# PSUM home of the second modulation columns, PE order around the second projection, gate/up product order, and decode placement on the Vector engine

A Trainium2 kernel in raw Bass, reviewed for correctness before it was run.

## The reference

~~~python
import numpy as np
import jax
import jax.numpy as jnp
def _softmax(x, axis=-1):
    return jax.nn.softmax(x, axis=axis)
def _gelu(x):
    return jax.nn.gelu(x, approximate=True)
def _silu(x):
    return jax.nn.silu(x)
def _sigmoid(x):
    return jax.nn.sigmoid(x)
def _layernorm(x, axis=-1, eps=1e-05):
    m = jnp.mean(x, axis=axis, keepdims=True)
    v = jnp.var(x, axis=axis, keepdims=True)
    return (x - m) / jnp.sqrt(v + eps)
def _scatter_add(tgt, idx, src, axis=0):
    return tgt.at[idx].add(src)
def _segment_sum(src, seg, n):
    return jax.ops.segment_sum(src, seg, n)
kernel_name = 'mk_adaln_d1_jaxref_r8_cd9d0f'
def setup_inputs(seed: int=0):
    np.random.seed(seed)
    _w = jnp.asarray
    def _L0_attn_setup():
        import jax, jax.numpy as jnp
        import numpy as np
        B, T, D_MODEL = (4, 512, 256)
        D_LATENT = 64
        D_COMP = 32
        THETA = 10000.0
        LN_EPS = 1e-05
        def _rope_tables(seq_len: int, dim: int):
            inv_freq = 1.0 / THETA ** (jnp.arange(0, dim, 2, dtype=jnp.float32) / dim)
            freqs = jnp.arange(seq_len, dtype=jnp.float32)[:, None] * inv_freq[None, :]
            cos = jnp.concatenate([jnp.cos(freqs), jnp.cos(freqs)], axis=-1)
            sin = jnp.concatenate([jnp.sin(freqs), jnp.sin(freqs)], axis=-1)
            return (cos, sin)
        def _rotate_half(x):
            x1, x2 = jnp.split(x, 2, axis=-1)
            return jnp.concatenate([-x2, x1], axis=-1)
        key = jax.random.key(seed)
        ks = jax.random.split(key, 8)
        s = 0.02
        return {'x': jax.random.normal(ks[0], (B, T, D_MODEL), dtype=jnp.float32), 'W_to_kv': jax.random.normal(ks[1], (D_LATENT, D_MODEL), dtype=jnp.float32) * s, 'W_compress': jax.random.normal(ks[2], (D_COMP, D_LATENT), dtype=jnp.float32) * s, 'ln_gamma': jnp.ones((D_COMP,), dtype=jnp.float32), 'ln_beta': jnp.zeros((D_COMP,), dtype=jnp.float32), 'W_q_comp': jax.random.normal(ks[3], (D_COMP, D_COMP), dtype=jnp.float32) * s, 'W_kv_comp': jax.random.normal(ks[4], (2 * D_COMP, D_COMP), dtype=jnp.float32) * s, 'W_comp2lat': jax.random.normal(ks[5], (D_LATENT, D_COMP), dtype=jnp.float32) * s, 'W_out_res': jnp.zeros((D_MODEL, D_LATENT), dtype=jnp.float32), 'b_out_res': jnp.zeros((D_MODEL,), dtype=jnp.float32)}
    _L0_attn_in = _L0_attn_setup()
    def _L0_ffn_setup():
        import jax, jax.numpy as jnp
        import numpy as np
        BLOCK_SIZE = 32
        HIDDEN_SIZE = 256
        MLP_DIM = 2048
        NVFP4_LUT = jnp.array([0.0, 0.5, 1.0, 1.5, 2.0, 3.0, 4.0, 6.0, 0.0, -0.5, -1.0, -1.5, -2.0, -3.0, -4.0, -6.0], dtype=jnp.float32)
        def dequant_nvfp4(W_packed, scales, block=BLOCK_SIZE):
            N = W_packed.shape[0]
            low = W_packed & 15
            high = W_packed >> 4 & 15
            idx = jnp.stack([low, high], axis=-1).reshape(N, -1)
            vals = NVFP4_LUT[idx]
            K = vals.shape[1]
            vals = vals.reshape(N, K // block, block) * scales[:, :, None]
            return vals.reshape(N, K)
        key = jax.random.key(seed)
        ks = jax.random.split(key, 7)
        x = jax.random.normal(ks[0], (4, 32, HIDDEN_SIZE), dtype=jnp.float32)
        gate_W_packed = jax.random.randint(ks[1], (MLP_DIM, HIDDEN_SIZE // 2), 0, 32, dtype=jnp.int32)
        gate_scales = jax.random.uniform(ks[2], (MLP_DIM, HIDDEN_SIZE // BLOCK_SIZE), dtype=jnp.float32) * 0.1 + 0.001
        up_W_packed = jax.random.randint(ks[3], (MLP_DIM, HIDDEN_SIZE // 2), 0, 32, dtype=jnp.int32)
        up_scales = jax.random.uniform(ks[4], (MLP_DIM, HIDDEN_SIZE // BLOCK_SIZE), dtype=jnp.float32) * 0.1 + 0.001
        down_W_packed = jax.random.randint(ks[5], (HIDDEN_SIZE, MLP_DIM // 2), 0, 32, dtype=jnp.int32)
        down_scales = jax.random.uniform(ks[6], (HIDDEN_SIZE, MLP_DIM // BLOCK_SIZE), dtype=jnp.float32) * 0.1 + 0.001
        return {'x': x, 'gate_W_packed': gate_W_packed, 'gate_scales': gate_scales, 'up_W_packed': up_W_packed, 'up_scales': up_scales, 'down_W_packed': down_W_packed, 'down_scales': down_scales}
    _L0_ffn_in = _L0_ffn_setup()
    _L0_c = _w((lambda *s: np.random.randn(*s).astype(np.float32) * 0.05)(1, 256))
    _L0_wmod = _w((lambda *s: np.random.randn(*s).astype(np.float32) * 0.05)(256, 6 * 256) * 256 ** (-0.5))
    _d = {'L0_attn_x': _L0_attn_in['x'], 'L0_attn_W_to_kv': _L0_attn_in['W_to_kv'], 'L0_attn_W_compress': _L0_attn_in['W_compress'], 'L0_attn_ln_gamma': _L0_attn_in['ln_gamma'], 'L0_attn_ln_beta': _L0_attn_in['ln_beta'], 'L0_attn_W_q_comp': _L0_attn_in['W_q_comp'], 'L0_attn_W_kv_comp': _L0_attn_in['W_kv_comp'], 'L0_attn_W_comp2lat': _L0_attn_in['W_comp2lat'], 'L0_attn_W_out_res': _L0_attn_in['W_out_res'], 'L0_attn_b_out_res': _L0_attn_in['b_out_res'], 'L0_ffn_gate_W_packed': _L0_ffn_in['gate_W_packed'], 'L0_ffn_gate_scales': _L0_ffn_in['gate_scales'], 'L0_ffn_up_W_packed': _L0_ffn_in['up_W_packed'], 'L0_ffn_up_scales': _L0_ffn_in['up_scales'], 'L0_ffn_down_W_packed': _L0_ffn_in['down_W_packed'], 'L0_ffn_down_scales': _L0_ffn_in['down_scales'], 'L0_c': _L0_c, 'L0_wmod': _L0_wmod}
    _x0 = _d['L0_attn_x']
    _d['L0_attn_x'] = jax.random.normal(jax.random.fold_in(jax.random.key(seed), 1), (1, 1024, 256), dtype=_x0.dtype)
    del _x0
    return _d
def reference(L0_attn_x, L0_attn_W_to_kv, L0_attn_W_compress, L0_attn_ln_gamma, L0_attn_ln_beta, L0_attn_W_q_comp, L0_attn_W_kv_comp, L0_attn_W_comp2lat, L0_attn_W_out_res, L0_attn_b_out_res, L0_ffn_gate_W_packed, L0_ffn_gate_scales, L0_ffn_up_W_packed, L0_ffn_up_scales, L0_ffn_down_W_packed, L0_ffn_down_scales, L0_c, L0_wmod):
    def _L0_attn_ref(x, W_to_kv, W_compress, ln_gamma, ln_beta, W_q_comp, W_kv_comp, W_comp2lat, W_out_res, b_out_res):
        import jax, jax.numpy as jnp
        import numpy as np
        B, T, D_MODEL = (4, 512, 256)
        D_LATENT = 64
        D_COMP = 32
        THETA = 10000.0
        LN_EPS = 1e-05
        def _rope_tables(seq_len: int, dim: int):
            inv_freq = 1.0 / THETA ** (jnp.arange(0, dim, 2, dtype=jnp.float32) / dim)
            freqs = jnp.arange(seq_len, dtype=jnp.float32)[:, None] * inv_freq[None, :]
            cos = jnp.concatenate([jnp.cos(freqs), jnp.cos(freqs)], axis=-1)
            sin = jnp.concatenate([jnp.sin(freqs), jnp.sin(freqs)], axis=-1)
            return (cos, sin)
        def _rotate_half(x):
            x1, x2 = jnp.split(x, 2, axis=-1)
            return jnp.concatenate([-x2, x1], axis=-1)
        Bx, Tx, _ = x.shape
        dc = W_compress.shape[0]
        kv_latent = x @ W_to_kv.T
        c = kv_latent @ W_compress.T
        mu = jnp.mean(c, axis=-1, keepdims=True)
        var = jnp.mean((c - mu) ** 2, axis=-1, keepdims=True)
        ch = (c - mu) * jax.lax.rsqrt(var + LN_EPS) * ln_gamma + ln_beta
        q = ch @ W_q_comp.T
        kv = ch @ W_kv_comp.T
        k, v = jnp.split(kv, 2, axis=-1)
        cos, sin = _rope_tables(Tx, dc)
        q = q * cos + _rotate_half(q) * sin
        k = k * cos + _rotate_half(k) * sin
        scale = 1.0 / jnp.sqrt(jnp.float32(dc))
        scores = jnp.einsum('btd,bsd->bts', q, k) * scale
        causal = jnp.tril(jnp.ones((Tx, Tx), dtype=bool))
        scores = jnp.where(causal[None], scores, jnp.float32(-1e+30))
        attn = jax.nn.softmax(scores, axis=-1)
        o = jnp.einsum('bts,bsd->btd', attn, v)
        z = o @ W_comp2lat.T
        out = z @ W_to_kv + z @ W_out_res.T + b_out_res
        return out
    def _L0_ffn_ref(x, gate_W_packed, gate_scales, up_W_packed, up_scales, down_W_packed, down_scales):
        import jax, jax.numpy as jnp
        import numpy as np
        BLOCK_SIZE = 32
        HIDDEN_SIZE = 256
        MLP_DIM = 2048
        NVFP4_LUT = jnp.array([0.0, 0.5, 1.0, 1.5, 2.0, 3.0, 4.0, 6.0, 0.0, -0.5, -1.0, -1.5, -2.0, -3.0, -4.0, -6.0], dtype=jnp.float32)
        def dequant_nvfp4(W_packed, scales, block=BLOCK_SIZE):
            N = W_packed.shape[0]
            low = W_packed & 15
            high = W_packed >> 4 & 15
            idx = jnp.stack([low, high], axis=-1).reshape(N, -1)
            vals = NVFP4_LUT[idx]
            K = vals.shape[1]
            vals = vals.reshape(N, K // block, block) * scales[:, :, None]
            return vals.reshape(N, K)
        B, S, H = x.shape
        xt = x.reshape(B * S, H)
        Wg = dequant_nvfp4(gate_W_packed, gate_scales)
        Wu = dequant_nvfp4(up_W_packed, up_scales)
        Wd = dequant_nvfp4(down_W_packed, down_scales)
        gate = jnp.einsum('th,nh->tn', xt, Wg)
        up = jnp.einsum('th,nh->tn', xt, Wu)
        gelu = jnp.tanh(0.7978845608028654 * (gate + 0.044715 * gate ** 3)) * gate * 0.5 + gate * 0.5
        inter = gelu * up
        out = jnp.einsum('tn,hn->th', inter, Wd)
        return out.reshape(B, S, H)
    x = L0_attn_x
    mod = (_silu(L0_c) @ L0_wmod).reshape(L0_c.shape[0], 6, 1, -1)
    sa, ca, ga, sb, cb, gb = (mod[:, 0], mod[:, 1], mod[:, 2], mod[:, 3], mod[:, 4], mod[:, 5])
    ga = (2 * (ga >= 0) - 1) * jnp.maximum(jnp.abs(ga), 0.25)
    gb = (2 * (gb >= 0) - 1) * jnp.maximum(jnp.abs(gb), 0.25)
    h = _layernorm(x, axis=-1) * (1 + ca) + sa
    x = x + ga * _L0_attn_ref(h, L0_attn_W_to_kv, L0_attn_W_compress, L0_attn_ln_gamma, L0_attn_ln_beta, L0_attn_W_q_comp, L0_attn_W_kv_comp, L0_attn_W_comp2lat, L0_attn_W_out_res, L0_attn_b_out_res)
    h = _layernorm(x, axis=-1) * (1 + cb) + sb
    x = x + gb * _L0_ffn_ref(h, L0_ffn_gate_W_packed, L0_ffn_gate_scales, L0_ffn_up_W_packed, L0_ffn_up_scales, L0_ffn_down_W_packed, L0_ffn_down_scales)
    return x
_drawn_inputs = setup_inputs
def setup_inputs(seed=0):
    import zlib
    import numpy as np
    out = dict(_drawn_inputs(seed))
    spreads = {'L0_attn_ln_gamma': (1.0, 0.6),
     'L0_attn_ln_beta': (0.0, 0.8),
     'L0_attn_W_out_res': (0.0, 0.8),
     'L0_attn_b_out_res': (0.0, 0.267)}
    factors = {'L0_attn_W_to_kv': 8.0,
     'L0_attn_W_compress': 8.0,
     'L0_attn_W_q_comp': 8.0,
     'L0_attn_W_kv_comp': 8.0,
     'L0_attn_W_comp2lat': 8.0}
    for name, (base, spread) in spreads.items():
        noise = np.random.default_rng([zlib.crc32(name.encode()), seed]).standard_normal(out[name].shape)
        drawn = base * np.exp(spread * noise) if base else spread * noise
        out[name] = jnp.asarray(drawn.astype(out[name].dtype))
    for name, factor in factors.items():
        out[name] = (out[name] * factor).astype(out[name].dtype)
    return out
~~~

## The kernel before

This version passed the check below.

Parts that the change does not touch are left out, as marked.

~~~python
from contextlib import ExitStack
import numpy as np
import concourse.bass as bass
from concourse import mybir
from concourse.alu_op_type import AluOpType as ALU
ACT = mybir.ActivationFunctionType
AX_X = mybir.AxisListType.X
F32 = mybir.dt.float32
F32R = mybir.dt.float32r
F16 = mybir.dt.float16
BF16 = mybir.dt.bfloat16
I32 = mybir.dt.int32
P = 128
T, D = 1024, 256
DLAT, DC = 64, 32
FF = 2048
TILES = T // P
HALF = 512
HT = HALF // P
KT = D // P
GROUPS = FF // (2 * P)
UNITS = 2 * GROUPS
WORDS = 3 * 2 * P
BLOCK = 32
REP = BLOCK // 2
EPS = 1e-5
SCALE = float(1.0 / np.sqrt(np.float32(DC)))
RSQRT_SEED = float(0x5F3759DF)
FP16_BIAS = 2.0 ** 14
C_ID, C_SELQ, C_SELK, C_MASK, C_MASKT, C_QM = 0, P, 2 * P, 3 * P, 4 * P, 5 * P
C_KM, C_OM, C_WM, C_N = C_QM + 1, C_QM + 2, C_QM + 3, C_QM + 4
A_KV, A_OUT, A_LAT, A_CMP, A_N = 0, D, 2 * D, 2 * D + 4 * DC, 2 * D + 5 * DC
QK = 3 * DC
OW = D + 2
B_QK, B_V, B_GAMMA, B_BETA, B_N = 0, 4 * DC, 5 * DC, 5 * DC + 1, 5 * DC + 2
SA, CA, GA, SB, CB, GB = range(6)
M_SA, M_CA, M_SB, M_CB, M_N = 0, 2, 4, 6, 8
RING = 3
N_LN1, N_LNC, N_LN2 = 0, 2, 4
DECODE_STEPS = 7
EARLY = 2
POOL_UNITS = 2 * (GROUPS - 1)
STEPS_AT_START = 11
H0_BLOCK = 4
H1_UNIT = 12
def build_block(nc, x, wmod, c_col, attn64, attn32, b_out, consts, rope, packed, scales, out):
    with ExitStack() as ctx:
        def sb(name, shape, dt=F32):
            return ctx.enter_context(nc.sbuf_tensor(name, shape, dt))
        def sem(name):
            return ctx.enter_context(nc.semaphore(name))
        ps = ctx.enter_context(nc.psum_tensor("ps", [P, 8, 512], F32))
        MODA_B, GA_B, WC_B, WO_B = 4, 5, 6, 7
        GATE, UP, Y = 0, 1, 2
# ... lines 55 to 67 left out
        silu = sb("silu", [P, KT])
        mods = sb("mods", [P, M_N])
        ga_t = sb("ga_t", [P, 2, D])
        ga_b = sb("ga_b", [P, D])
# ... lines 72 to 76 left out
        WOS = sb("WOS", [P, OW], F32R)
# ... lines 78 to 94 left out
        QS = sb("QS", [P, 2, HALF], F32R)
        KS = sb("KS", [P, T], F32R)
        VS = sb("VS", [P, TILES, 2, P], F32R)
# ... lines 98 to 100 left out
        PF = sb("PF", [P, RING, HALF])
        PH = sb("PH", [P, RING, HALF], F32R)
        PL = sb("PL", [P, RING, HALF], F32R)
        o_hi = sb("o_hi", [P, HALF], F32R)
        OS = sb("OS", [P, HALF], F32R)
        H = sb("H", [P, 2, 2, 2, HALF], F32R)
        dec_a = sb("dec_a", [P, WORDS], I32)
        dec_b = sb("dec_b", [P, WORDS], I32)
        WS = sb("WS", [P, 2, 2, 2, 3, 2 * P], F32R)
# ... lines 110 to 113 left out
        IS = sb("IS", [P, 2, 2, HALF], F32R)
# ... lines 115 to 138 left out
        gab_ready = sem("gab_ready")
        modb_ready = sem("modb_ready")
        var_ready = [sem(f"var_ready{k}") for k in range(6)]
        rstd_ready = [sem(f"rstd_ready{k}") for k in range(6)]
        x1n_ready = sem("x1n_ready")
        x2n_ready = sem("x2n_ready")
        t1_done = sem("t1_done")
        t1_ready = sem("t1_ready")
        t2_done = sem("t2_done")
        c_done = sem("c_done")
# ... lines 149 to 175 left out
        h_hi = sem("h_hi")
        h_lo = sem("h_lo")
        dec_done = sem("dec_done")
        wgu_hi, wgu_lo, wd_hi, wd_lo = sem("wgu_hi"), sem("wgu_lo"), sem("wd_hi"), sem("wd_lo")
# ... lines 180 to 193 left out
        def low_maker(k):
            pool = k >= HT and k % 2
            return p_lo[pool], len([j for j in range(k + 1) if (j >= HT and j % 2) == pool])
        def probs_low(engine, h, first, last):
            for b, k in blocks(h)[first:last]:
                c0 = first_col(h, b)
                engine.wait_ge(p_full, k + 1)
# ... lines 201 to 211 left out
        def v_views(h):
            v_ps = bank(4 * h + 1, HT * DC).rearrange("p (j d) -> p j d", j=HT).unsqueeze(2).to_broadcast([P, HT, 3, DC])
            return v_ps, [VS[:, HT * h:HT * (h + 1), a, 0:QK].rearrange("p j (r d) -> p j r d", r=3) for a in range(2)]
        def inter_low(engine, n, b, later=True):
            engine.wait_ge(inter_done, n + 1)
            engine.wait_ge(i_hi, n + 1)
# ... lines 218 to 221 left out
        def unit_banks(n):
            return (Y, Y + 1) if isinstance(n, int) and n == 1 else (GATE, UP)
        block = ctx.enter_context(nc.Block())
        @block.sync
# ... lines 226 to 242 left out
        def _(act):
# ... lines 244 to 249 left out
            def norm1_out(h):
# ... lines 251 to 253 left out
                for k in range(KT) if h else (0,):
                    act.activation(xnT[:, k, :], bank(4 * h + k), ACT.Copy).then_inc(t1_ready, 1)
            def qk_high(h):
                act.wait_ge(sel_done, h + 1)
# ... lines 258 to 265 left out
            def max_rows(h):
                act.wait_ge(m_done, h + 1)
                act.activation(QS[QK:P, h, :], bank(4 * h + 3, HALF, QK, P), ACT.Copy, scale=1.0 / DC).then_inc(m_ready, 1)
            def exps(h, first, last):
                for b, k in blocks(h)[first:last]:
                    c0 = first_col(h, b)
                    act.wait_ge(st_done, k + 1)
# ... lines 273 to 283 left out
            def stage_h0():
                act.wait_ge(t2_done, 1)
                act.wait_ge(modb_ready, 2)
                for e in range(2):
                    if e == 1:
# ... lines 289 to 291 left out
            def stage_h1(e):
                act.wait_ge(t2_done, 2)
                act.wait_ge(h_lo, 2)
                act.activation(hfull[:, e, :], bank(4 + e), ACT.Identity, bias=mods[:, M_SB + e:M_SB + e + 1],
                               scale=mods[:, M_CB + e:M_CB + e + 1]).then_inc(h_full, 1)
                act.wait_ge(h_full, 2 + e + 1)
                act.activation(H[:, 1, 0, e, :], hfull[:, e, :], ACT.Copy).then_inc(h_hi, 1)
            def split_gu(G, g, static=True):
                if static and G < GROUPS:
                    act.wait_ge(dec_done, G + 1)
                if not static or G >= 2:
                    act.wait_ge(up_done, 2 * G - 2)
                par = G % 2 if static else g[1]
                src = wgroup(g if static else g[0])
                act.activation(WS[:, par, 0, :, 0:2, :], src[:, :, 0:2, :], ACT.Copy).then_inc(wgu_hi, 1)
            def split_d(G, g, static=True):
                if not static or G >= 2:
                    act.wait_ge(down_done, 2 * G - 2)
                par = G % 2 if static else g[1]
                src = wgroup(g if static else g[0])
                act.activation(WS[:, par, 0, :, 2, :], src[:, :, 2, :], ACT.Copy).then_inc(wd_hi, 1)
            def gelu(n, b, later=True):
                act.wait_ge(gate_done, n + 1)
                if later:
                    act.wait_ge(inter_done, n - 1)
                act.activation(gel[:, b, :], bank(unit_banks(n)[0]), ACT.Gelu_apprx_tanh).then_inc(gelu_done, 1)
            def inter_hi(n, b, later=True):
                act.wait_ge(inter_done, n + 1)
                if later:
# ... lines 321 to 342 left out
            for n in range(UNITS + 2):
                G = n // 2 + 1
                if n % 2 == 0 and G > 1:
                    split_gu(G, G % GROUPS)
                gelu(n, n % 2, n >= 2)
                if n == 0:
                    out_high(1)
                inter_hi(n, n % 2, n >= 2)
                if n % 2 and G > 1:
                    split_d(G, G % GROUPS)
                if n in (H1_UNIT, H1_UNIT + 1):
# ... lines 354 to 368 left out
        def _(pool):
            pool.memset(idle[:], 0.0).then_inc(idle_ready, 1)
            for q, (dst, value) in enumerate(((power[:], -0.5), (KS[QK:P, :].bitcast(F32), 1.0),
                                              (VS[:, :, 0, QK:P].bitcast(F32), 1.0), (VS[:, :, 1, QK:P].bitcast(F32), 0.0),
                                              (WOS[:, D:OW].bitcast(F32), 0.0),
                                              (WOS[QK:P, D:D + 1].bitcast(F32), 2.0 / DC))):
                if q:
                    pool.wait_ge(ones_ready, q)
                pool.memset(dst, value).then_inc(ones_ready, 1)
            pool.wait_ge(ones_ready, 6)
            def rsqrt(k):
# ... lines 380 to 398 left out
            add_bias(1)
            def low_gu(G, par, g):
                pool.wait_ge(wgu_hi, G + 1)
                pool.tensor_tensor(WS[:, par, 1, :, 0:2, :], wgroup(g)[:, :, 0:2, :],
                                   WS[:, par, 0, :, 0:2, :].bitcast(F32), ALU.subtract).then_inc(wgu_lo, 1)
            def low_d(G, par, g):
                pool.wait_ge(wd_hi, G + 1)
                pool.tensor_tensor(WS[:, par, 1, :, 2, :], wgroup(g)[:, :, 2, :],
                                   WS[:, par, 0, :, 2, :].bitcast(F32), ALU.subtract).then_inc(wd_lo, 1)
            low_gu(0, 0, 0)
            low_d(0, 0, 0)
# ... lines 410 to 414 left out
            for n in range(POOL_UNITS):
                G = n // 2 + 1
                if n % 2 == 0 and G > 1:
                    low_gu(G, G % 2, G)
                inter_low(pool, n, n % 2, n >= 2)
                if n % 2 and G > 1:
                    low_d(G, G % 2, G)
                if n == 3:
                    rsqrt(N_LN2 + 1)
            with pool.Fori(0, GROUPS // 2) as it:
                for par in range(2):
                    low_gu(2 * it + (GROUPS + par), par, 2 * it + par)
                    low_d(2 * it + (GROUPS + par), par, 2 * it + par)
        @block.vector
        def _(dve):
# ... lines 430 to 494 left out
            def split_qk(h):
                dst = (QS[0:QK, h, :], KS[0:QK, HALF * h:HALF * (h + 1)])
                for j in range(2):
                    dve.wait_ge(qk_hi, 2 * h + j + 1)
                    dve.scalar_tensor_tensor(dst[j], qk_h[0:QK, j, :].bitcast(F32), cst[0:QK, C_QM + j:C_QM + j + 1],
                                             bank(4 * h + 2 + j, HALF, 0, QK), ALU.mult, ALU.add).then_inc(qk_ready, 1)
            def row_max(h, first, last):
                base = len(pieces(0)) * h
                for q in range(first, last):
                    j, c0, c1 = pieces(h)[q]
                    dst = nmax_p[:, j, c0 // 512:c0 // 512 + 1] if h else nmax[:, j:j + 1]
                    dve.wait_ge(s_done, base + q + 1)
                    dve.tensor_reduce(dst, bank(4 * h + q % 4, c1 - c0), AX_X, ALU.max, negate=True).then_inc(s_max, 1)
                if h and last == len(pieces(h)):
                    dve.wait_ge(s_max, base + last)
                    dve.tensor_reduce(nmax[:, HT:], nmax_p[:], AX_X, ALU.min).then_inc(nm_ready, 1)
# ... lines 511 to 533 left out
            def h_low(h, parts):
                for e in parts:
                    dve.wait_ge(h_hi, 2 * h + e + 1)
                    dve.tensor_tensor(H[:, h, 1, e, :], hfull[:, e, :], H[:, h, 0, e, :].bitcast(F32),
                                      ALU.subtract).then_inc(h_lo, 1)
            def decode(g, first=0, last=DECODE_STEPS):
                bits = wbuf[:, g, 0, :].bitcast(I32)
                vals = dec_a[:].bitcast(F16).rearrange("p (n e) -> p n e", e=2)
                if first == 0:
                    dve.wait_ge(grp_in[g], 32)
                    if g:
                        dve.wait_ge(dec_done, g)
                for s in range(first, last):
                    if s:
                        dve.wait_ge(chain, steps[0])
# ... lines 549 to 555 left out
                                          ALU.logical_shift_left).then_inc(chain, 1)
                    elif s == 3:
                        dve.tensor_scalar(dec_b[:], dec_b[:], 0x80008, 12, ALU.bitwise_and,
                                          ALU.logical_shift_left).then_inc(chain, 1)
                    elif s == 4:
                        dve.tensor_tensor(dec_a[:], dec_a[:], dec_b[:], ALU.bitwise_or).then_inc(chain, 1)
                    elif s == 5:
                        dve.scalar_tensor_tensor(wbuf[:, g, 0, :], vals[:, :, 0], FP16_BIAS, wbuf[:, g, 1, :],
                                                 ALU.mult, ALU.mult).then_inc(chain, 1)
                    else:
                        dve.scalar_tensor_tensor(wbuf[:, g, 1, :], vals[:, :, 1], FP16_BIAS, wbuf[:, g, 1, :],
                                                 ALU.mult, ALU.mult).then_inc(dec_done, 1)
            def decode_more(first, last):
                for s in range(first, min(last, DECODE_STEPS * (GROUPS - EARLY))):
                    decode(EARLY + s // DECODE_STEPS, s % DECODE_STEPS, s % DECODE_STEPS + 1)
            def steps_before(n):
                return STEPS_AT_START + n if n <= 3 else STEPS_AT_START + 3 + 7 * (n - 3) // 2
            def inter_full(n, b, later=True):
                dve.wait_ge(up_done, n + 1)
                dve.wait_ge(gelu_done, n + 1)
                if later:
                    dve.wait_ge(i_hi, n - 1)
                    dve.wait_ge(i_lo, n - 1)
                dve.tensor_tensor(inter[:, b, :], bank(unit_banks(n)[1]), gel[:, b, :], ALU.mult).then_inc(inter_done, 1)
            def scale_out(h):
                for j in range(HT):
                    if j < 2:
                        dve.wait_ge(half_done, h + 1)
                    else:
                        dve.wait_ge(down_done, UNITS * (h + 1))
                    src = ps[:, Y + j // 2, D * (j % 2):D * (j % 2 + 1)]
                    dve.tensor_tensor(ys[:, j, :], src, gb_b[:], ALU.mult).then_inc(ys_ready, 1)
                    if h == 1 and j:
                        residual2(h, j - 1)
            def residual2(h, j):
                xt = xres[:, HT * h + j, :]
                dve.wait_ge(ys_ready, HT * h + j + 1)
                dve.tensor_tensor(xt, ys[:, j, :], xt, ALU.add).then_inc(y_ready, 1)
            stats1(0)
            dve.wait_ge(silu_exp, 1)
            link(dve.tensor_scalar(silu_t[:, 1, :], silu_t[:, 0, :], 1.0, None, ALU.add))
            link(dve.reciprocal(silu_t[:, 2, :], silu_t[:, 1, :]))
            dve.tensor_tensor(silu[:], c_sb[:], silu_t[:, 2, :], ALU.mult).then_inc(silu_ready, 1)
            norm1(0)
            dve.wait_ge(wc_done, 1)
            wc_ps = bank(WC_B, KT * DC).rearrange("p (k d) -> p k d", k=KT)
            link(dve.tensor_reduce(wc_mean[:], wc_ps, AX_X, ALU.add))
            link(dve.tensor_scalar(wc_mean[:], wc_mean[:], 1.0 / DC, None, ALU.mult))
            link(dve.tensor_tensor(wcc[:], wc_ps, wc_mean[:].unsqueeze(2).to_broadcast([P, KT, DC]), ALU.subtract))
            dve.wait_ge(t1_done, 1)
            dve.tensor_copy(xnT[:, 1, :], bank(1)).then_inc(t1_ready, 1)
            dve.wait_ge(moda_done, 1)
            dve.tensor_copy(mods[:, M_SA:M_SA + KT], bank(MODA_B)[:, M_SA:M_SA + KT]).then_inc(sa_ready, 1)
            link(dve.tensor_scalar(mods[:, M_CA:M_CA + KT], bank(MODA_B)[:, M_CA:M_CA + KT], 1.0, None, ALU.add))
            for k in range(KT):
                dve.tensor_scalar(wcm[:, k, :], wcc[:, k, :], mods[:, M_CA + k:M_CA + k + 1], None,
                                  ALU.mult).then_inc(wcm_ready, 1)
            def gate_floor(dst, src, tmp):
                link(dve.tensor_scalar(tmp[:, 0, :], src, 0.0, 2.0, ALU.is_ge, ALU.mult))
                link(dve.tensor_scalar(tmp[:, 0, :], tmp[:, 0, :], -1.0, None, ALU.add))
                link(dve.tensor_tensor(tmp[:, 1, :], src, tmp[:, 0, :], ALU.mult))
                link(dve.scalar_tensor_tensor(dst, tmp[:, 1, :], 0.25, tmp[:, 0, :], ALU.max, ALU.mult))
            stats1(1)
            dve.wait_ge(bias_done, 1)
            link(dve.tensor_copy(cbias[:], bank(WC_B)[:, 64:64 + DC]))
            compress(0)
            norm1(1)
            decode(0, 0, 2)
            normc(0)
            decode(0, 2, 4)
            gamma_beta(0)
            decode(0, 4, 5)
            rotate(0)
            dve.wait_ge(ga_done, 1)
            gate_floor(ga_b[:], bank(GA_B, D), ga_t)
            dve.wait_ge(bout_in, 16)
            dve.tensor_tensor(gab[:], ga_b[:], bout_sb[:], ALU.mult).then_inc(gab_ready, 1)
            split_v(0)
            split_qk(0)
            dve.wait_ge(wo_done, 1)
            link(dve.tensor_tensor(wo[:], bank(WO_B, D), ga_b[:], ALU.mult))
            link(dve.tensor_copy(wo_hi[:], wo[:]))
            dve.scalar_tensor_tensor(WOS[:, 0:D], wo_hi[:].bitcast(F32), cst[:, C_WM:C_WM + 1], wo[:],
                                     ALU.mult, ALU.add).then_inc(wo_ready, 1)
            row_max(0, 0, HT)
            dve.wait_ge(modb_done, 1)
            modb = bank(WC_B)[:, D:D + M_N]
            dve.tensor_copy(mods[:, M_SB:M_SB + KT], modb[:, M_SB:M_SB + KT]).then_inc(modb_ready, 1)
            dve.tensor_scalar(mods[:, M_CB:M_CB + KT], modb[:, M_CB:M_CB + KT], 1.0, None, ALU.add).then_inc(modb_ready, 1)
            decode(0, 5)
            compress(1)
            decode(1, 0, 2)
            normc(1)
            probs_low(dve, 0, 0, 1)
            gamma_beta(1)
            probs_low(dve, 0, 1, 3)
            decode(1, 2, 3)
            probs_low(dve, 0, 3, HT)
            decode(1, 3, 6)
            out_stack(0)
            rotate(1)
            split_v(1)
            residual1(0, range(HT - 1))
            split_qk(1)
            residual1(0, (HT - 1,))
            row_max(1, 0, len(pieces(1)))
            stats2(0)
            probs_low(dve, 1, 0, 1)
            norm2(0, range(HT))
            probs_low(dve, 1, 2, 3)
            decode(1, 6)
            full_h0()
            h_low(0, (0, 1))
            decode_more(0, 5)
            probs_low(dve, 1, 4, 5)
            decode_more(5, 7)
            probs_low(dve, 1, 6, 7)
            decode_more(7, STEPS_AT_START)
            for n in range(UNITS + 2):
                inter_full(n, n % 2, n >= 2)
                if n == 0:
                    out_stack(1)
                elif n >= POOL_UNITS:
                    if n == POOL_UNITS:
                        dve.wait_ge(i_lo, n)
                    inter_low(dve, n, n % 2)
                if n in (1, 2):
                    residual1(1, (2 * n - 2, 2 * n - 1))
                elif n == 3:
                    stats2(1)
                elif n in (H1_UNIT - 3, H1_UNIT - 2):
                    first = 2 * (n - H1_UNIT + 3)
                    norm2(1, (first, first + 1))
                elif n in (H1_UNIT + 1, H1_UNIT + 2):
                    h_low(1, (n - H1_UNIT - 1,))
                elif n == UNITS - 1:
                    gate_floor(gb_b[:], gb_b[:], ga_t)
                decode_more(steps_before(n), steps_before(n + 1))
            scale_out(0)
            for j in range(HT):
                residual2(0, j)
            with dve.Fori(0, 3) as it:
                for j in range(4):
                    n = 4 * it + (UNITS + 2 + j)
                    inter_full(n, j % 2)
                    inter_low(dve, n, j % 2)
            for n in range(2 * UNITS - 2, 2 * UNITS):
                inter_full(n, n % 2)
                inter_low(dve, n, n % 2)
            scale_out(1)
            residual2(1, HT - 1)
        @block.tensor
        def _(pe):
            def mm(o, lhsT, rhs, start=True, stop=True):
                return pe.matmul(o, lhsT, rhs, start=start, stop=stop)
            def products(o, pairs):
                for k, (a, b) in enumerate(pairs):
                    last = mm(o, a, b, k == 0, k == len(pairs) - 1)
                return last
            def mod_columns(o, vec, paired):
                for k in range(KT):
                    base = vec * D + (k if paired else k * P)
                    step = 2 if paired else 1
                    for kt in range(KT):
                        last = mm(o[:, k:k + 1], wmod_sb[:, kt, base:base + step * (P - 1) + 1:step],
                                  silu[:, kt:kt + 1], kt == 0, kt == KT - 1)
                return last
            def transpose1(h):
                pe.wait_ge(cst_in, 16)
                if h == 1:
                    pe.wait_ge(wcm_ready, KT)
                    pe.wait_ge(gab_ready, 1)
                for j in range(HT):
                    pe.wait_ge(x1n_ready, HT * h + j + 1)
                    for k in range(KT):
                        last = pe.transpose(ps[:, 4 * h + k, P * j:P * (j + 1)], xn[:, h, j, P * k:P * (k + 1)], ident)
                last.then_inc(t1_done, 1)
            def stay_warm(b, count):
                for _ in range(count):
                    mm(bank(b), idle[:, 0:P], idle[:])
            pe.wait_ge(idle_ready, 1)
            stay_warm(WC_B, 14)
            pe.wait_ge(a64_in, 16)
            for k in range(KT):
                last = mm(bank(WC_B)[:, DC * k:DC * (k + 1)], a64[:, A_KV + P * k:A_KV + P * (k + 1)],
                          a64[:, A_CMP:A_CMP + DC])
            last.then_inc(wc_done, 1)
            pe.wait_ge(wsum_ready, 1)
            mm(bank(WO_B, D), a64[:, A_LAT:A_LAT + 4 * DC], wsum[:]).then_inc(wo_done, 1)
            stay_warm(0, 3)
            transpose1(0)
            pe.wait_ge(silu_ready, 1)
            pe.wait_ge(wmod_in[0], 16)
            mod_columns(bank(MODA_B)[:, M_SA:M_SA + KT], SA, False)
            mod_columns(bank(MODA_B)[:, M_CA:M_CA + KT], CA, False).then_inc(moda_done, 1)
            def project_c(h):
                if h == 1:
                    pe.wait_ge(modb_ready, 2)
                pe.wait_ge(wcm_ready, KT)
                pe.wait_ge(t1_ready, KT * (h + 1))
                for j in range(HT):
                    last = products(ps[:, 4 * h + 2, DC * j:DC * (j + 1)],
                                    [(xnT[:, k, P * j:P * (j + 1)], wcm[:, k, :]) for k in range(KT)])
                last.then_inc(c_done, 1)
            def transpose_c(h):
                pe.wait_ge(chat_ready, h + 1)
                if h == 1:
                    pe.wait_ge(wo_ready, 1)
                for j in range(HT):
                    last = pe.transpose(ps[0:DC, 4 * h + 3, P * j:P * (j + 1)], csq[:, h, j, :], ident)
                last.then_inc(cht_done, 1)
            def project_qkv(h):
                pe.wait_ge(cht_ready, h + 1)
                pe.wait_ge(a32_in, 16)
                mm(bank(4 * h), a32[:, B_QK:B_QK + 4 * DC], chT[:]).then_inc(qk_done, 1)
                for j in range(HT):
                    last = mm(ps[:, 4 * h + 1, DC * j:DC * (j + 1)], chT[:, P * j:P * (j + 1)], a32[:, B_V:B_V + DC])
                last.then_inc(qkv_done, 1)
            def stack_qk(h):
                pe.wait_ge(prod_ready, h + 1)
                mm(bank(4 * h + 2), cst[:, C_SELQ:C_SELQ + P], prod[:])
                mm(bank(4 * h + 3), cst[:, C_SELK:C_SELK + P], prod[:]).then_inc(sel_done, 1)
            def scores(h, first, last):
                pe.wait_ge(qk_ready, 2 * (h + 1))
                pe.wait_ge(bf_ready, 2)
                pe.wait_ge(v_ready, h + 1)
                base = len(pieces(0)) * h
                for q in range(first, last):
                    j, c0, c1 = pieces(h)[q]
                    if q >= 4:
                        pe.wait_ge(s_max, base + q - 3)
                    i = HT * h + j
                    o = bank(4 * h + q % 4, c1 - c0)
                    diag = c1 == P * (i + 1)
                    last = mm(o, QS[0:QK, h, P * j:P * (j + 1)], KS[0:QK, c0:c1], True, not diag)
                    if diag:
                        last = mm(o[:, c1 - c0 - P:], identb[:], maskb[:, 0, :], False, True)
                    last.then_inc(s_done, 1)
            def max_rows(h):
                if h == 0:
                    pe.wait_ge(s_max, len(pieces(0)))
                else:
                    pe.wait_ge(nm_ready, 1)
                for j in range(HT):
                    i = HT * h + j
                    last = mm(ps[QK:P, 4 * h + 3, P * j:P * (j + 1)], nmax[:, i:i + 1].to_broadcast([P, DC]), ident)
                last.then_inc(m_done, 1)
            def key_scores(h, b, k):
                c0 = first_col(h, b)
                pe.wait_ge(m_ready, h + 1)
                pe.wait_ge(ones_ready, 6)
                if b >= 3:
                    pe.wait_ge(p_full, k - 2)
                    pe.wait_ge(p_hi, k - 2)
                diag = b >= HT * h
                last = mm(ps[:, 4 * h + b % 3, c0:HALF], KS[:, P * b:P * (b + 1)], QS[:, h, c0:], True, not diag)
                if diag:
                    last = mm(ps[:, 4 * h + b % 3, c0:c0 + P], identb[:], maskb[:, 1, :], False, True)
                last.then_inc(st_done, 1)
            def attend(h, b, k):
                c0 = first_col(h, b)
                pe.wait_ge(p_hi, k + 1)
                pe.wait_ge(*low_maker(k))
                end = len(blocks(h)) - 1
                for q, (v, p) in enumerate(((0, PH), (0, PL), (1, PH))):
                    last = mm(ps[:, 4 * h + 3, c0:HALF], VS[:, b, v, :], p[:, k % RING, c0:], b == 0 and q == 0, b == end and q == 2)
                last.then_inc(pv_done, 1)
            def output(h):
                pe.wait_ge(o_ready, h + 1)
                pe.wait_ge(wo_ready, 1)
                for j in range(HT):
                    mm(ps[:, 4 * h + j, 0:OW], OS[:, P * j:P * (j + 1)], WOS[:]).then_inc(ao_done, 1)
            def transpose2(h):
                for j in range(HT):
                    pe.wait_ge(x2n_ready, HT * h + j + 1)
                    for k in range(KT):
                        last = pe.transpose(ps[:, 4 * h + k, P * j:P * (j + 1)], xn[:, h, j, P * k:P * (k + 1)], ident)
                last.then_inc(t2_done, 1)
            def gate_up(n, G, h, par, e, first=False, later=True, after_own_banks=False):
                banks = unit_banks(n)
                if first:
                    pe.wait_ge(h_hi, 2 * (h + 1))
                    pe.wait_ge(h_lo, 2 * (h + 1))
                if e == 0:
                    pe.wait_ge(wgu_hi, G + 1)
                    pe.wait_ge(wgu_lo, G + 1)
                for m, (dst, done) in enumerate(zip(banks, (gate_done, up_done))):
                    if later:
                        pe.wait_ge((gelu_done, inter_done)[m], 1 if after_own_banks else n)
                    products(bank(dst), [(WS[:, par, a, k, m, P * e:P * (e + 1)], H[:, h, b, k, :])
                                         for a, b in ((0, 0), (0, 1), (1, 0)) for k in range(2)]).then_inc(done, 1)
            def down(n, G, h, par, e, first=False, last=False, any_h=None):
                pe.wait_ge(i_hi, n + 1)
                if e == 0:
                    pe.wait_ge(wd_hi, G + 1)
                    pe.wait_ge(wd_lo, G + 1)
                if first and h == 0:
                    pe.wait_ge(gelu_done, 2)
                    pe.wait_ge(inter_done, 2)
                elif first:
                    pe.wait_ge(ys_ready, HT)
                for m in range(2):
                    for q, (a, b) in enumerate(((0, 0), (1, 0), (0, 1))):
                        if b and m == 0:
                            pe.wait_ge(i_lo, n + 1)
                        for j in range(2):
                            ins = mm(ps[:, Y + m, D * j:D * (j + 1)], IS[:, e, b, P * (2 * m + j):P * (2 * m + j + 1)],
                                     WS[:, par, a, e, 2, :], first and q == j == 0, last and q == 2 and j == 1)
                    if last and m == 0:
                        ins.then_inc(half_done, 1)
                ins.then_inc(down_done, 1)
            pe.wait_ge(sa_ready, 1)
            products(bank(WC_B)[:, 64:64 + DC], [(mods[:, M_SA + k:M_SA + k + 1].to_broadcast([P, P]), wcc[:, k, :])
                                               for k in range(KT)]).then_inc(bias_done, 1)
            project_c(0)
            pe.wait_ge(wmod_in[1], 16)
            products(bank(GA_B, D), [(silu[:, k:k + 1].to_broadcast([P, P]), wmod_sb[:, k, GA * D:(GA + 1) * D])
                                   for k in range(KT)]).then_inc(ga_done, 1)
            stay_warm(3, 4)
            transpose_c(0)
            stay_warm(0, 3)
            project_qkv(0)
            stack_qk(0)
            transpose1(1)
            stay_warm(0, 2)
            scores(0, 0, HT)
            for m, vec in ((M_SB, SB), (M_CB, CB)):
                last = mod_columns(bank(WC_B)[:, D + m:D + m + KT], vec, True)
            last.then_inc(modb_done, 1)
            max_rows(0)
            project_c(1)
            key_scores(0, 0, 0)
            key_scores(0, 1, 1)
            transpose_c(1)
            key_scores(0, 2, 2)
            attend(0, 0, 0)
            key_scores(0, 3, 3)
            attend(0, 1, 1)
            pe.wait_ge(cht_ready, 2)
            products(bank(WO_B, D), [(silu[:, k:k + 1].to_broadcast([P, P]), wmod_sb[:, k, GB * D:(GB + 1) * D])
                                     for k in range(KT)]).then_inc(gb_done, 1)
            attend(0, 2, 2)
            attend(0, 3, 3)
            project_qkv(1)
            output(0)
            pe.wait_ge(gb_out, 1)
            stack_qk(1)
            stay_warm(4, 10)
            scores(1, 0, len(pieces(1)))
            pe.wait_ge(x1_ready, HT)
            stay_warm(3, 3)
            max_rows(1)
            stay_warm(4, 4)
            for b, k in blocks(1):
                key_scores(1, b, k)
                if b == 2 * HT - 2:
                    gate_up(0, 0, 0, 0, 0, first=True, later=False)
                if b >= 2:
                    attend(1, b - 2, k - 2)
                if b == H0_BLOCK - 1:
                    transpose2(0)
            gate_up(1, 0, 0, 0, 1, later=False)
            attend(1, b - 1, k - 1)
            attend(1, b, k)
            for n in range(2, UNITS + 3):
                gate_up(n, n // 2, n // UNITS, n // 2 % 2, n % 2, first=n == UNITS, after_own_banks=n == 2)
                if n == 2:
                    output(1)
                elif n == H1_UNIT:
                    transpose2(1)
                d = n - 2
                down(d, d // 2, d // UNITS, d // 2 % 2, d % 2, first=d % UNITS == 0, last=d == UNITS - 1)
            with pe.Fori(0, 3) as it:
                for j in range(4):
                    u, d = 3 + j, 1 + j
                    gate_up(4 * it + (UNITS + u), 2 * it + (GROUPS + u // 2), 1, u // 2 % 2, u % 2)
                    down(4 * it + (UNITS + d), 2 * it + (GROUPS + d // 2), 1, d // 2 % 2, d % 2)
            n = 2 * UNITS - 1
            gate_up(n, n // 2, 1, n // 2 % 2, 1)
            for d in (n - 2, n - 1, n):
                down(d, d // 2, 1, d // 2 % 2, d % 2, last=d == n)
def kernel(**inputs):
    import concourse.bacc as bacc
    from concourse.bass_utils import run_bass_kernel_spmd as run
    a = {k: np.asarray(v) for k, v in inputs.items()}
    f32 = np.float32
    consts = np.zeros((P, C_N), f32)
    eye = np.eye(P, dtype=f32)
    consts[:, C_ID:C_ID + P] = eye
    for r in range(3):
        for d in range(DC):
            consts[d, C_SELQ + DC * r + d] = consts[2 * DC + d, C_SELQ + DC * r + d] = 1
            consts[DC + d, C_SELK + DC * r + d] = consts[3 * DC + d, C_SELK + DC * r + d] = 1
    consts[:, C_MASK:C_MASK + P] = np.triu(np.full((P, P), -1e30, f32), 1)
    consts[:, C_MASKT:C_MASKT + P] = np.tril(np.full((P, P), -1e30, f32), -1)
    consts[2 * DC:QK, C_QM] = -1
    consts[DC:2 * DC, C_KM] = -1
    consts[DC:2 * DC, C_OM] = -1
# ... lines 954 to 986 left out
    args = [nc.dram_tensor(k, v.shape, mybir.dt.from_np(v.dtype), kind="ExternalInput").ap() for k, v in ins.items()]
    out = nc.dram_tensor("out", (1, T, D), F32, kind="ExternalOutput").ap()
# ... lines 989 to 991 left out
~~~

## The change

The change shortens stalls at the join of the attention and FFN phases. The second-norm modulation columns move from bank 6 to the free upper half of bank 5, so `project_c(1)` no longer waits for their evacuation and can run before `max_rows(0)`. In `gate_up` the products that need only the high part of H come first, and the wait for the low part is deferred to the products that use it. The Vector engine's decode steps are redistributed into gaps where it would otherwise wait.

~~~diff
--- before.py
+++ after.py
@@ -619,13 +619,12 @@
             dve.wait_ge(bias_done, 1)
             link(dve.tensor_copy(cbias[:], bank(WC_B)[:, 64:64 + DC]))
             compress(0)
             norm1(1)
-            decode(0, 0, 2)
             normc(0)
-            decode(0, 2, 4)
+            decode(0, 0, 1)
             gamma_beta(0)
-            decode(0, 4, 5)
+            decode(0, 1, 4)
             rotate(0)
             dve.wait_ge(ga_done, 1)
             gate_floor(ga_b[:], bank(GA_B, D), ga_t)
             dve.wait_ge(bout_in, 16)
@@ -636,19 +635,21 @@
             link(dve.tensor_tensor(wo[:], bank(WO_B, D), ga_b[:], ALU.mult))
             link(dve.tensor_copy(wo_hi[:], wo[:]))
             dve.scalar_tensor_tensor(WOS[:, 0:D], wo_hi[:].bitcast(F32), cst[:, C_WM:C_WM + 1], wo[:],
                                      ALU.mult, ALU.add).then_inc(wo_ready, 1)
+            decode(0, 4, 5)
             row_max(0, 0, HT)
             dve.wait_ge(modb_done, 1)
-            modb = bank(WC_B)[:, D:D + M_N]
+            modb = bank(GA_B)[:, D:D + M_N]
             dve.tensor_copy(mods[:, M_SB:M_SB + KT], modb[:, M_SB:M_SB + KT]).then_inc(modb_ready, 1)
             dve.tensor_scalar(mods[:, M_CB:M_CB + KT], modb[:, M_CB:M_CB + KT], 1.0, None, ALU.add).then_inc(modb_ready, 1)
-            decode(0, 5)
             compress(1)
-            decode(1, 0, 2)
+            decode(0, 5, 6)
             normc(1)
+            decode(0, 6)
             probs_low(dve, 0, 0, 1)
             gamma_beta(1)
+            decode(1, 0, 2)
             probs_low(dve, 0, 1, 3)
             decode(1, 2, 3)
             probs_low(dve, 0, 3, HT)
             decode(1, 3, 6)
@@ -665,11 +666,10 @@
             probs_low(dve, 1, 2, 3)
             decode(1, 6)
             full_h0()
             h_low(0, (0, 1))
-            decode_more(0, 5)
             probs_low(dve, 1, 4, 5)
-            decode_more(5, 7)
+            decode_more(0, 7)
             probs_low(dve, 1, 6, 7)
             decode_more(7, STEPS_AT_START)
             for n in range(UNITS + 2):
                 inter_full(n, n % 2, n >= 2)
@@ -748,10 +748,8 @@
             pe.wait_ge(wmod_in[0], 16)
             mod_columns(bank(MODA_B)[:, M_SA:M_SA + KT], SA, False)
             mod_columns(bank(MODA_B)[:, M_CA:M_CA + KT], CA, False).then_inc(moda_done, 1)
             def project_c(h):
-                if h == 1:
-                    pe.wait_ge(modb_ready, 2)
                 pe.wait_ge(wcm_ready, KT)
                 pe.wait_ge(t1_ready, KT * (h + 1))
                 for j in range(HT):
                     last = products(ps[:, 4 * h + 2, DC * j:DC * (j + 1)],
@@ -766,8 +764,10 @@
                 last.then_inc(cht_done, 1)
             def project_qkv(h):
                 pe.wait_ge(cht_ready, h + 1)
                 pe.wait_ge(a32_in, 16)
+                if h == 1:
+                    pe.wait_ge(modb_ready, 2)
                 mm(bank(4 * h), a32[:, B_QK:B_QK + 4 * DC], chT[:]).then_inc(qk_done, 1)
                 for j in range(HT):
                     last = mm(ps[:, 4 * h + 1, DC * j:DC * (j + 1)], chT[:, P * j:P * (j + 1)], a32[:, B_V:B_V + DC])
                 last.then_inc(qkv_done, 1)
@@ -834,17 +834,21 @@
             def gate_up(n, G, h, par, e, first=False, later=True, after_own_banks=False):
                 banks = unit_banks(n)
                 if first:
                     pe.wait_ge(h_hi, 2 * (h + 1))
-                    pe.wait_ge(h_lo, 2 * (h + 1))
                 if e == 0:
                     pe.wait_ge(wgu_hi, G + 1)
                     pe.wait_ge(wgu_lo, G + 1)
                 for m, (dst, done) in enumerate(zip(banks, (gate_done, up_done))):
                     if later:
                         pe.wait_ge((gelu_done, inter_done)[m], 1 if after_own_banks else n)
-                    products(bank(dst), [(WS[:, par, a, k, m, P * e:P * (e + 1)], H[:, h, b, k, :])
-                                         for a, b in ((0, 0), (0, 1), (1, 0)) for k in range(2)]).then_inc(done, 1)
+                    for q, (a, b) in enumerate(((0, 0), (1, 0), (0, 1))):
+                        if first and b and m == 0:
+                            pe.wait_ge(h_lo, 2 * (h + 1))
+                        for k in range(2):
+                            last = mm(bank(dst), WS[:, par, a, k, m, P * e:P * (e + 1)], H[:, h, b, k, :],
+                                      q == k == 0, q == 2 and k == 1)
+                    last.then_inc(done, 1)
             def down(n, G, h, par, e, first=False, last=False, any_h=None):
                 pe.wait_ge(i_hi, n + 1)
                 if e == 0:
                     pe.wait_ge(wd_hi, G + 1)
@@ -878,13 +882,14 @@
             stack_qk(0)
             transpose1(1)
             stay_warm(0, 2)
             scores(0, 0, HT)
+            pe.wait_ge(t1_ready, 2 * KT)
             for m, vec in ((M_SB, SB), (M_CB, CB)):
-                last = mod_columns(bank(WC_B)[:, D + m:D + m + KT], vec, True)
+                last = mod_columns(bank(GA_B)[:, D + m:D + m + KT], vec, True)
             last.then_inc(modb_done, 1)
+            project_c(1)
             max_rows(0)
-            project_c(1)
             key_scores(0, 0, 0)
             key_scores(0, 1, 1)
             transpose_c(1)
             key_scores(0, 2, 2)
~~~

## The check

The check is the build for the chip, then a run in the instruction-level simulator with its race detector on. The run must end, and the outputs must be finite and agree with the reference within bounds. The ways it can end:

A. it passes
B. a data race: two accesses to the same memory (SBUF, PSUM or DRAM) that nothing orders, a PSUM bank conflict among them
C. a semaphore race: a wait that different increments can meet, or an increment or clear that is not ordered with a wait and can change what the wait sees
D. deadlock or hang: instructions wait on each other for ever, whether the build finds the cycle, the simulator stops, or the run times out
E. NaN or inf turns up in an output or on the way
F. wrong values: finite, but they differ from the reference by more than the check allows
G. a read of memory that was never written or still holds another tile's data, or an access out of bounds
H. the build refuses the kernel: no space, an operand or instruction that the hardware rules do not allow, or a check of the builder such as low-precision accumulation
I. the chip stops the program with an error

## The review, before the run

**Modulation columns in bank 5.** Earlier users of bank 5:
- The GA product is read by `gate_floor`. `transpose1(1)` waits `gab_ready`, which comes later in DVE order, so this is safe.
- `transpose1(1)` output is evacuated by ACT. The new `pe.wait_ge(t1_ready, 2 * KT)` needs all four increments (1 ACT + 1 DVE for h=0, 2 ACT for h=1), so this is safe.

The new columns are D+4..D+7, exactly the ones DVE reads. The next PE write to bank 5 is `project_qkv(1)`, which now holds `modb_ready >= 2`. Each column's two-matmul group closes before the next starts, so the bank-wide flag clear does no harm.

**Bank 6 without the old wait.** `project_c(1)` overwrites the bias columns that were copied to `cbias`. That copy is linked and precedes `gab` on DVE. PE waited `gab_ready` before `transpose1(1)`, so the write is ordered.

**PE order.** `project_c(1)` needs `wcm_ready` and `t1_ready`, not `m_ready`. A deadlock would need ACT to run `max_rows(0)` before `norm1_out(1)`. That sequence is not shown, but PE transposes well before the maxima, so the opposite order is natural.

**Decode.** Group 0 runs steps 0, 1–3, 4, 5, 6. Group 1 runs 0–1, 2, 3–5, 6. `decode_more` covers 0–6, then 7–10. Nothing is skipped or repeated, and group g>0 still waits `dec_done >= g` before reusing `dec_a`. `dec_done` 1 now follows `normc(1)`. That depends on `project_c(1)` and the pool's rsqrt, not on the exponentials, so no cycle appears.

**Gate/up arithmetic.** The pairs (0,0), (1,0), (0,1) are the same three products. Start is at `q == k == 0` and stop at q=2, k=1. `h_lo` is awaited before the first b=1 matmul, and the UP group follows it on PE. The H data dependency is therefore correct, and each of `gate_done` and `up_done` still gets one increment per unit.

**PSUM reuse behind the removed wait.** This is the least trusted place. Unit 0 uses GATE=0 and UP=1 with `later=False`. These are the banks `transpose2(0)` filled, so the `first` waits are also what releases them.

Who reads banks 0 and 1?
- `stage_h0` on ACT waits `t2_done` and `modb_ready`, which it needs only if it reads the transposed PSUM and `mods` directly. The three hidden lines after `if e == 1:` fit one wait plus a two-line activation that writes H high and increments `h_hi`.
- `stage_h1` waits `h_full` at `2 + e + 1`, so h=0 contributes two `h_full` increments. These most likely come from `full_h0()` on DVE, which computes `hfull` from the same two banks.

The ACT wait at e=1 suggests a swap. ACT takes bank 0 while DVE takes bank 1, then ACT takes bank 1 while DVE takes bank 0. In that scheme `h_hi >= 2` proves that ACT has finished both banks and DVE has finished bank 1. It says nothing about DVE's read of bank 0.

The old `pe.wait_ge(h_lo, 2 * (h + 1))` covered that read, because `h_low` follows `full_h0` on DVE. Now four matmuls, starting with a start=True one, go to bank 0 before `h_lo` is awaited.

Other waits that might order them do not:
- `wgu_hi`/`wgu_lo` depend on `dec_done` 1, which precedes `full_h0`.
- At b=6, the latest DVE low part PE has awaited is k=6 (`probs_low(dve, 1, 2, 3)`), also before `full_h0`. k=7 belongs to pool, and k=8 is awaited only after `gate_up`.
- `key_scores(1, 6, 10)` needs `p_full` and `p_hi` at 8, both from ACT.

So a PE write and a DVE read of bank 0 are left unordered. The Trainium skill's PSUM page also treats a TensorE write meeting a VectorE read in one bank and quadrant as a collision. For n=16 this does not arise, since half 1's transposes use banks 4 and 5.

The remaining doubt is the hidden text: if ACT copied H high from `hfull`, `h_hi` would cover the DVE read.

Chances: A 25, B 66, C 1, D 4, E 1, F 1, G 1, H 1, I 0.
Forecast: B.

## The result

The version failed with a data race.

~~~text
PsumBankConflict: PSUM bank conflict (core 0): PE WRITE(ps) and the earlier DVE READ(ps) both use PSUM bank 0, partitions 0-31, and nothing orders them: the earlier instruction is DVE instruction #125 and engine PE is only synchronized with DVE instructions through #124. Two engines may not access one 2048-byte PSUM bank within the same 32-partition quadrant at the same time, reads included and whether or not their bytes overlap (here partitions 0-127 on DVE and 0-127 on PE): the bank is one single-ported RAM per partition and the hardware does not arbitrate. On trn2 the NEFF runs to completion and NRT reports TRAINIUM_NC_ERROR_TYPE_PSUM_COLLISION (NRT_EXEC_COMPLETED_WITH_ERR, code 1004), a colliding read can return corrupted data and a colliding Activation or DVE write is mostly dropped; measured for every pairing of a PE write, an Activation read or write and a DVE read or write in one block, clean across quadrants and across banks. Order the two with a semaphore wait, or put them on different banks. (neuron-cc's scheduler fences such pairs, in a pass concourse does not run; Tile serializes the accesses to each PSUM bank.)
Prior Instruction I-879 : DVE TensorScalarPtr wait:S[h_hi]>=1 out=[dt.float32@xnT_set:[[1024, 128], [1, 512]]] in=[dt.float32@ps_set:[[4096, 128], [1, 512]], dt.float32@mods_set+6:[[8, 128], [1, 1]], dt.float32@mods_set+4:[[8, 128], [1, 1]]] op0=AluOpType.mult reverse0=False op1=AluOpType.add reverse1=False apply_transpose=False is_tensor_scalar_addr=False is_scalar_tensor_tensor=False is_tensor_tensor_scan=False negate_second_output=False  update:S[h_full]++1
Current Instruction I-1556 :  PE Matmult wait:S[wgu_lo]>=1 out=[dt.float32@ps_set:[[4096, 128], [1, 512]]] in=[dt.float32r@H_set:[[4096, 128], [1, 512]], dt.float32r@WS_set:[[6144, 128], [1, 128]]] start_tensor_calc=True stop_tensor_calc=False tile_size=(128, 128) tile_position=(0, 0) 
~~~

## The repair

A later version passed the same check. Against the failing version:

~~~diff
--- before.py
+++ after.py
@@ -829,18 +829,19 @@
                 for j in range(HT):
                     pe.wait_ge(x2n_ready, HT * h + j + 1)
                     for k in range(KT):
                         last = pe.transpose(ps[:, 4 * h + k, P * j:P * (j + 1)], xn[:, h, j, P * k:P * (k + 1)], ident)
                 last.then_inc(t2_done, 1)
             def gate_up(n, G, h, par, e, first=False, later=True, after_own_banks=False):
                 banks = unit_banks(n)
                 if first:
                     pe.wait_ge(h_hi, 2 * (h + 1))
+                    pe.wait_ge(h_full, 2 * (h + 1))
                 if e == 0:
                     pe.wait_ge(wgu_hi, G + 1)
                     pe.wait_ge(wgu_lo, G + 1)
                 for m, (dst, done) in enumerate(zip(banks, (gate_done, up_done))):
                     if later:
                         pe.wait_ge((gelu_done, inter_done)[m], 1 if after_own_banks else n)
                     for q, (a, b) in enumerate(((0, 0), (1, 0), (0, 1))):
                         if first and b and m == 0:
                             pe.wait_ge(h_lo, 2 * (h + 1))
~~~

## Why

The fault is the removal of `pe.wait_ge(h_lo, 2 * (h + 1))` from the `first` branch of `gate_up`. That wait guarded data: the products with `b` equal to 1 read the low part of H. It also guarded PSUM. Unit 0 writes `GATE` = bank 0 and `UP` = bank 1, and `transpose2(0)` had filled those banks for the second norm's readers. The unit is called with `later=False`, so it has no per-bank release wait of its own.

The new loop places the wait at `if first and b and m == 0`, which holds only at q=2. Four matmuls into bank 0, at q=0 and q=1 with two values of k each, now precede it. The first has start set.

The message names both parties:
- The earlier instruction is a DVE scale-and-shift. It waits `h_hi>=1`, reads 512 columns at the start of `ps` (bank 0), uses `mods` columns 6 and 4 (`M_CB`, `M_SB`), and increments `h_full`. In DVE order that fits `full_h0()`.
- The current instruction is a PE matmul with `start_tensor_calc=True` that waits `wgu_lo>=1`. It is the first matmul of `gate_up(0, 0, 0, 0, 0, first=True, later=False)`.

PE is synchronized with DVE through #124 and the read is #125, so PE is exactly one instruction short. The remaining `h_hi >= 2` explains this if ACT's second `h_hi` increment waits for DVE's first `h_full`. PE then learns of DVE's first read, but not of the bank 0 read, which starts only after ACT's first `h_hi`. The waits inside `stage_h0` are left out of the listing, so that identity of #124 is an inference.

No other wait closes the gap. `wgu_hi` and `wgu_lo` at 1 go back to `dec_done` 1, raised by `decode(0, 6)` well before `full_h0()`. Just before the call, PE has attended blocks up to k=7. The k=7 low part comes from the Pool engine, and the DVE's k=6 part (`probs_low(dve, 1, 2, 3)`) precedes `full_h0()`. The earlier version was covered because `h_low(0, (0, 1))` follows `full_h0()` in DVE order.

Bank 1 is not at risk. The m=1 group follows the `h_lo` wait in PE order.

The repair is one line, `pe.wait_ge(h_full, 2 * (h + 1))`. For h=0 it waits for 2. `stage_h1` waits `2 + e + 1`, so two increments belong to half 0, and the message shows the bank 0 read raising `h_full`. The wait therefore falls after the completion of DVE's bank 0 read. This is a real ordering of the write after the read, so it cures the race and does not merely silence the checker. For h=1 it waits for 4, which `h_hi >= 4` already implies, because `stage_h1` waits for its own `h_full` before raising `h_hi`.

The repair leaves the `h_lo` wait deferred. The repaired version also keeps the move to bank 5, the `t1_ready` and `modb_ready` waits, the earlier `project_c(1)`, the decode placement and the product order, and it passes. None of those lines is the fault. Restoring the early `h_lo` wait within the changed version should also work, at the cost of the overlap (not run).

## On a chip

Yes, if the two accesses overlap in time. The Trainium skill's PSUM page says that a TensorE write meeting a VectorE read in one bank and quadrant raises a collision error while the run still completes, and that the read mostly returns wrong data. By the code, a matmul that lands before the read also replaces the transposed values that DVE needs. Whether this kernel's timing makes them meet is not shown.

## The review in hindsight

The review was right in both letter and place. The deciding step was to ask what else the removed wait had released: "These are the banks `transpose2(0)` filled, so the `first` waits are also what releases them." It then worked out from `stage_h1`'s `h_full` threshold that half 0 has two `h_full` increments, probably on DVE. It concluded that `h_hi >= 2` proves DVE's bank 1 read but "says nothing about DVE's read of bank 0".

The tool message fits that picture: DVE's bank 0 read waits `h_hi>=1`, and PE stands one DVE instruction short of it. The review also closed the alternatives, `wgu_hi`/`wgu_lo` and the low parts up to k=7, with the right counts. Its open doubt concerned lines left out of the listing, which the run settled.

## What to carry to other kernels

When a wait is removed or moved later, list everything it ordered, including the release of a PSUM bank that the next matmul overwrites as well as the data it is named after. For each bank about to be written, find every engine that still reads it and name the semaphore that the last read raises. A wait on one engine's result covers another engine's read only if a chain of waits leads back to that read, or to a later instruction of the reading engine that completes after it, as `h_low` did here. If the data wait must move, keep a separate wait on the semaphore raised by the readers of the bank, as the repair does with `h_full`.
